# A change to a kernel

A Trainium2 kernel in raw Bass. Each change is traced through the code before it is run; then its result is given, and at the end why.

## The inputs

From the reference program:

~~~python
kernel_name = 'mk_conv_seq_d2_conv_nhwc768_r4_f8eabc'
~~~

The reference program's inputs, by name, type and shape:

~~~text
x: float32 [8, 16, 16, 192]
L0_conv_qkv_w: float32 [192, 576]
L0_conv_qkv_b: float32 [576]
L0_conv_proj_w: float32 [192, 192]
L0_conv_proj_b: float32 [192]
L0_conv_rel_pos_h: float32 [27, 16]
L0_conv_rel_pos_w: float32 [27, 16]
L0_conv_norm1_w: float32 [192]
L0_conv_norm1_b: float32 [192]
L0_conv_norm2_w: float32 [192]
L0_conv_norm2_b: float32 [192]
L0_conv_fc1_w: float32 [192, 768]
L0_conv_fc1_b: float32 [768]
L0_conv_fc2_w: float32 [768, 192]
L0_conv_fc2_b: float32 [192]
L1_conv_ln1_g: float32 [192]
L1_conv_ln1_b: float32 [192]
L1_conv_w_qkv: float32 [192, 576]
L1_conv_b_qkv: float32 [576]
L1_conv_w_proj: float32 [192, 192]
L1_conv_b_proj: float32 [192]
L1_conv_rel_pos_h: float32 [27, 16]
L1_conv_rel_pos_w: float32 [27, 16]
L1_conv_ln2_g: float32 [192]
L1_conv_ln2_b: float32 [192]
L1_conv_w_fc1: float32 [192, 768]
L1_conv_b_fc1: float32 [768]
L1_conv_w_fc2: float32 [768, 192]
L1_conv_b_fc2: float32 [192]
~~~

## The kernel

This version passes the check below. Parts that the changes do not touch are left out, as marked.

~~~python
from contextlib import ExitStack
import concourse.bass as bass
from concourse import mybir
F32 = mybir.dt.float32
F32R = mybir.dt.float32r
ALU = mybir.AluOpType
ACT = mybir.ActivationFunctionType
AX = mybir.AxisListType.X
P = 128
IMAGES, SIDE, D = 8, 16, 192
TOK = SIDE * SIDE
TILES = TOK // P
HEADS = 12
HD = D // HEADS
WS = 14
EDGE = SIDE - WS
MLP = 4 * D
MC = MLP // P
LO = D - P
QKV = 3 * D
WCOLS = 2 * D + 2 * P
GH = HEADS // 2
GF = GH * HD
GR = GH * WS
VW = HD + 1
NSEG = 3
NEG = -1.0e30
SETUP_DVE = 2 * 3
STACK_SETUP = 2 * (TILES + 1)
ZEROED = 2 + 2 + 2
COLS = 4 + 4 + MC + 2
V_LOADS = 16 * 2 * 3
W_LOADS = 16 * 2 * 5
STACK_ON_DVE = [h in (9, 10) for h in range(HEADS)]
EPS = (1e-5, 1e-6)
R_QLO, R_RHI, R_RLO, R_MASK, R_MAX = 2 * HD, 3 * HD, 3 * HD + 2 * WS, 3 * HD + 4 * WS, 3 * HD + 4 * WS + 4
KROWS = 3 * HD
LAYER_IN = ["qkv_w", "qkv_b", "proj_w", "proj_b", "fc1_w", "fc2_w", "fc2_b"]
CONSTS = ["ident", "key_rows", "query_mask", "pad_mask", "head_mask"]
def build(nc, x, layers, const, out):
    x_t = x.rearrange("b h w d -> (b h w) d").rearrange("(t p) d -> p t d", p=P)
    out_t = out.rearrange("b h w d -> (b h w) d").rearrange("(t p) d -> p t d", p=P)
    with ExitStack() as ctx:
        def sb(name, shape, dt=F32):
            return ctx.enter_context(nc.sbuf_tensor(name, shape, dt))
        def sem(name):
            return ctx.enter_context(nc.semaphore(name))
        X = sb("X", [P, IMAGES * TILES, D])
        ident = sb("ident", [P, P])
        key_rows = sb("key_rows", [P, TOK])
        query_mask = sb("query_mask", [P, TILES, 4])
        pad_mask = sb("pad_mask", [P, NSEG, TILES * HEADS])
        head_mask = sb("head_mask", [GF, GH])
        minus_half = sb("minus_half", [P, TILES])
        wqkv_in = sb("wqkv_in", [P, 2, WCOLS])
        w1_in = sb("w1_in", [P, 2, MLP])
        wqkv_hi, wqkv_lo = sb("wqkv_hi", [P, 2, WCOLS], F32R), sb("wqkv_lo", [P, 2, WCOLS], F32R)
        w1_hi, w1_lo = sb("w1_hi", [P, 2, MLP], F32R), sb("w1_lo", [P, 2, MLP], F32R)
        wp, w2, qkvb, pb, b2, columns, n1, n2, b1, rel, rel_heads, kb, kb_blocks = ([] for _ in range(13))
        for L in range(2):
            wp.append(sb(f"wp{L}", [P, 2, D]))
            w2.append(sb(f"w2{L}", [P, MC, D]))
            qkvb.append(sb(f"qkvb{L}", [P, QKV]))
            pb.append(sb(f"pb{L}", [P, D]))
            b2.append(sb(f"b2{L}", [P, D]))
            columns.append(sb(f"columns{L}", [P, COLS]))
            n1.append(columns[L][:, 0:4].rearrange("p (c w) -> p c w", c=2))
            n2.append(columns[L][:, 4:8].rearrange("p (c w) -> p c w", c=2))
            b1.append(columns[L][:, 8:8 + MC])
            rel.append(sb(f"rel{L}", [GF, 2, 2 * WS - 1]))
            rel_heads.append(sb(f"rel_heads{L}", [GF, 2, 2 * WS - 1, GH]))
            kb.append(columns[L][0:GF, 8 + MC:COLS])
            kb_blocks.append(sb(f"kb_blocks{L}", [GF, 2, GH]))
        norm_s = [sb(f"norm_s{i}", [P, TILES, 6]) for i in range(2)]
        norm_mv = [sb(f"norm_mv{i}", [P, TILES, 2]) for i in range(2)]
        norm_var = [sb(f"norm_var{i}", [P, TILES]) for i in range(2)]
# ... lines 77 to 84 left out
        RW = 2 * HEADS * WS + HEADS
# ... lines 86 to 91 left out
        v_ones = [sb(f"v_ones{i}", [P, TILES, HEADS, VW]) for i in range(2)]
# ... lines 93 to 99 left out
        row_max = sb("row_max", [P, HEADS, TILES])
        top = sb("top", [P, TILES, HEADS])
        neg_top = sb("neg_top", [P, TILES, 2, HEADS], F32R)
        neg_top_t = sb("neg_top_t", [2 * HEADS, TOK], F32R)
        pad_sum = sb("pad_sum", [P, TILES, HEADS])
        pad_out = sb("pad_out", [P, TILES, HEADS, HD])
        NP = 2
        probs = [sb(f"probs{i}", [P, 2, TOK]) for i in range(NP)]
        den = sb("den", [P, TILES, HEADS])
        att = sb("att", [P, TILES, D])
        att_t = sb("att_t", [P, 2, TOK])
        hid = sb("hid", [P, MC, TOK])
        def bank(name):
            return ctx.enter_context(nc.psum_tensor(name, [P, 512], F32))
        FB = bank("front")
        TB, QB = bank("stack_transposes"), bank("by_query")
        KB = [bank(f"by_key{i}") for i in range(2)]
        VB = bank("times_v")
        BB = [bank(f"back{i}") for i in range(2)]
        def fc1_psum(m):
            return BB[(1, 0, 1)[m // 2]][:, (m % 2) * TOK:(m % 2 + 1) * TOK]
        s_x0, s_x, s_const = sem("x0_loaded"), sem("x_loaded"), sem("const_loaded")
        s_vec, s_w, s_wx, s_wy = sem("vectors_loaded"), sem("weights_loaded"), sem("wqkv_loaded"), sem("w1_loaded")
        s_zero = sem("buffers_zeroed")
        s_setup, s_stack0 = sem("vectors_ready"), sem("stack_constants_ready")
        s_kb = sem("k_bias_scaled")
        s_wxs, s_wxh, s_wxl = sem("wqkv_scaled"), sem("wqkv_hi_done"), sem("wqkv_lo_done")
# ... lines 127 to 142 left out
        s_v = sem("v_copied")
        s_pmax, s_psub, s_pexp = sem("pad_segment_max"), sem("pad_shifted"), sem("pad_exp")
        s_psum, s_pcomb, s_pmask, s_pqb, s_ptop = (sem(n) for n in (
            "pad_segment_sum", "pad_combined", "pad_masked", "pad_with_q_bias", "pad_top"))
        s_tr = sem("stacks_transposed")
        s_sta, s_std = sem("stacks_ready_by_act"), sem("stacks_ready_by_dve")
        s_s, s_smax = sem("scores_by_query"), sem("row_max")
        s_top, s_nhi, s_nlo = sem("top"), sem("neg_top_hi"), sem("neg_top_lo")
        s_nt, s_nto, s_nd = sem("neg_top_transposed"), sem("neg_top_t_ready"), sem("neg_top_stacked")
        s_padhalf = sem("pad_sum_of_two")
        s_wsub, s_wexp, s_wmul, s_padsum, s_padout = (sem(n) for n in (
            "pad_weight_arg", "pad_weight_exp", "pad_weight", "pad_sum", "pad_out"))
        s_st, s_ex, s_av = sem("scores_by_key"), sem("probs"), sem("prob_times_v")
        s_n1, s_n2, s_att = sem("att_sums"), sem("att_reciprocal"), sem("att_normalised")
        s_at, s_ato, s_pr = sem("att_transposed"), sem("att_t_ready"), sem("projection")
        s_xb, s_xa, s_xb2 = sem("x_plus_proj_bias"), sem("x_after_attention"), sem("x_plus_fc2_bias")
        s_f1, s_ge, s_f2, s_xm = sem("fc1"), sem("gelu"), sem("fc2"), sem("x_after_mlp")
        s_out = sem("out_stored")
        def settle(eng, n):
            if not isinstance(n, int):
                eng.nop(nofuse=True)
        def x_slot(n0, n):
            return X[:, bass.ds((n - n0) * TILES, TILES), :] if not isinstance(n, int) \
                else X[:, (n - n0) * TILES:(n - n0 + 1) * TILES, :]
        def run(eng, *steps):
            def iteration(i, items):
                for slot in range(HEADS):
                    for step in steps:
                        for d in items:
                            n, L, par = i(d)
                            step(n, L, par, slot - HEADS * d)
            def static(i):
                items = [d for d in (-2, -1, 0, 1) if 0 <= i + d < 2 * IMAGES]
                iteration(lambda d: (i + d, (i + d) // IMAGES, (i + d) % 2), items)
            for i in range(-1, 3):
                static(i)
            for L in range(2):
                first = IMAGES * L + 3
                with eng.Fori(0, (IMAGES - 4) // 2, 1) as j:
                    for odd in range(2):
                        iteration(lambda d: (j * 2 + (first + odd + d), L, (first + odd + d) % 2), (-2, -1, 0, 1))
                for i in range(first + IMAGES - 4, first + IMAGES if L == 0 else 2 * IMAGES + 2):
                    static(i)
        def peeled(n):
            return isinstance(n, int)
        def from_second(n):
            return not peeled(n) or n >= 2
        block = ctx.enter_context(nc.Block())
        @block.sync
        def _(sp):
            def load_wqkv(L):
                w = layers[L]["qkv_w"]
                sp.dma_start(wqkv_in[:, 0, 0:QKV], w[0:P, :]).then_inc(s_wx, 16)
                sp.dma_start(wqkv_in[0:LO, 1, 0:QKV], w[P:D, :]).then_inc(s_wx, 16)
                sp.dma_start(wqkv_in[LO:P, 1, 0:QKV], w[P:D, :]).then_inc(s_wx, 16)
            def load_w1(L):
                w = layers[L]["fc1_w"]
                sp.dma_start(w1_in[:, 0, :], w[0:P, :]).then_inc(s_wy, 16)
                sp.dma_start(w1_in[0:LO, 1, :], w[P:D, :]).then_inc(s_wy, 16)
                sp.dma_start(w1_in[LO:P, 1, :], w[P:D, :]).then_inc(s_wy, 16)
            sp.dma_start(x_slot(0, 0), x_t[:, 0:TILES, :]).then_inc(s_x0, 16)
            load_wqkv(0)
            for name, tile in zip(CONSTS, (ident, key_rows, query_mask, pad_mask, head_mask)):
                sp.dma_start(tile[:], const[name]).then_inc(s_const, 16)
            for L in range(2):
                p = layers[L]
                sp.dma_start(qkvb[L][:, :], p["qkv_b"].unsqueeze(0).broadcast_to([P, QKV])).then_inc(s_vec, 16)
                sp.dma_start(rel[L][:, :, :], p["rel"]).then_inc(s_vec, 16)
                sp.dma_start(columns[L][:, :], p["columns"]).then_inc(s_vec, 16)
            sp.dma_start(X[:, TILES:, :], x_t[:, TILES:, :]).then_inc(s_x, 16)
            load_w1(0)
            for L in range(2):
                p = layers[L]
                for tile, name in ((pb[L], "proj_b"), (b2[L], "fc2_b")):
                    sp.dma_start(tile[:, :], p[name].unsqueeze(0).broadcast_to([P, D])).then_inc(s_w, 16)
                sp.dma_start(wp[L][:, 0, :], p["proj_w"][0:P, :]).then_inc(s_w, 16)
                sp.dma_start(wp[L][0:LO, 1, :], p["proj_w"][P:D, :]).then_inc(s_w, 16)
                sp.dma_start(w2[L][:, :, :], p["fc2_w"].rearrange("(m f) n -> f m n", f=P)).then_inc(s_w, 16)
            sp.wait_ge(s_wxl, 1)
            sp.wait_ge(s_wxh, 1)
            load_wqkv(1)
            def stack_neg_top(n, L, par, t):
                if t == 13:
                    sp.wait_ge(s_nto, n + 1)
                    settle(sp, n)
                    sp.wait_ge(s_s, HEADS * (n + 1))
                    settle(sp, n)
                    for part in range(2):
                        sp.dma_start(q_stack[par][R_MAX + part:R_MAX + part + 1, :, :].bitcast(F32),
                                     neg_top_t[part * HEADS:(part + 1) * HEADS, :].bitcast(F32)).then_inc(s_nd, 16)
            def store(n, L, par, t):
                if t == 35 and peeled(n) and n == 0:
                    sp.wait_ge(s_wyl, 1)
                    sp.wait_ge(s_wyh, 1)
                    load_w1(1)
                if t == 35 and L == 1:
                    sp.wait_ge(s_xm, n + 1)
                    settle(sp, n)
                    dst = out_t[:, bass.ds((n - IMAGES) * TILES, TILES), :] if not peeled(n) \
                        else out_t[:, (n - IMAGES) * TILES:(n - IMAGES + 1) * TILES, :]
                    sp.dma_start(dst, x_slot(IMAGES, n)).then_inc(s_out, 16)
            run(sp, stack_neg_top, store)
            sp.wait_ge(s_out, 16 * IMAGES)
        @block.gpsimd
        def _(pool):
            pool.memset(wqkv_in[:, :, QKV:WCOLS], 0.0).then_inc(s_zero, 1)
            pool.memset(minus_half[:, :], -0.5).then_inc(s_zero, 1)
            for par in range(2):
                pool.memset(v_ones[par][:, :, :, HD:VW], 1.0).then_inc(s_zero, 1)
            pool.wait_ge(s_zero, ZEROED)
            pool.wait_ge(s_const, 16 * len(CONSTS))
            def constant_rows(par):
                for a in range(TILES):
                    pool.tensor_copy(q_stack_tok[par][:, a, :, R_MASK:R_MASK + 4],
                                     query_mask[:, a, :].unsqueeze(1).broadcast_to([P, HEADS, 4])).then_inc(s_stack0, 1)
                pool.tensor_copy(k_stack[par][:, :, :],
                                 key_rows[:, :].unsqueeze(1).broadcast_to([P, HEADS, TOK])).then_inc(s_stack0, 1)
            def rstd(i, n):
                pool.wait_ge(n_var[i], n + 1)
                pool.wait_ge(n_hat[i], n)
                settle(pool, n)
                pool.tensor_tensor(norm_rstd[i][:, :], norm_var[i][:, :], minus_half[:, :],
                                   ALU.pow).then_inc(n_rstd[i], 1)
            def add_bias(L, n, bias, done):
                xs = x_slot(IMAGES * L, n)
                pool.tensor_tensor(xs, xs, bias[:, :].unsqueeze(1).broadcast_to([P, TILES, D]),
                                   ALU.add).then_inc(done, 1)
            def split_weights(L):
                pool.wait_ge(s_wx, 48 * (L + 1))
                pool.tensor_scalar(wqkv_in[:, :, D:2 * D], wqkv_in[:, :, D:2 * D], HD ** -0.5, None,
                                   ALU.mult).then_inc(s_wxs, 1)
                pool.wait_ge(s_wxs, L + 1)
                pool.wait_ge(s_qkv, 3 * IMAGES * L)
                pool.tensor_copy(wqkv_hi[:, :, :], wqkv_in[:, :, :]).then_inc(s_wxh, 1)
                pool.wait_ge(s_wxh, L + 1)
                pool.tensor_tensor(wqkv_lo[:, :, :], wqkv_in[:, :, :], wqkv_hi[:, :, :].bitcast(F32),
                                   ALU.subtract).then_inc(s_wxl, 1)
            def split_w1(L):
                pool.wait_ge(s_wy, 48 * (L + 1))
                pool.wait_ge(s_f1, MC * IMAGES * L)
                pool.tensor_copy(w1_hi[:, :, :], w1_in[:, :, :]).then_inc(s_wyh, 1)
                pool.wait_ge(s_wyh, L + 1)
                pool.tensor_tensor(w1_lo[:, :, :], w1_in[:, :, :], w1_hi[:, :, :].bitcast(F32),
                                   ALU.subtract).then_inc(s_wyl, 1)
            def biases_and_pads(n, L, par, t):
# ... lines 288 to 307 left out
                            last = pool.tensor_tensor(dst[:, :, lo:hi], src[:, :, lo:hi],
                                                      m.broadcast_to([P, 2 * HEADS, hi - lo]), ALU.subtract)
                    last.then_inc(s_psub, 1)
                if t == 2:
                    pool.wait_ge(s_qkvo, 3 * (n + 1))
                    if from_second(n):
                        pool.wait_ge(s_av, HEADS * (n - 1))
                    settle(pool, n)
                    pool.tensor_copy(v_ones[par][:, :, :, 0:HD],
                                     v_new[:, :, :].rearrange("p a (h c) -> p a h c", c=HD)).then_inc(s_v, 1)
                if t == 9:
                    pool.wait_ge(s_psum, n + 1)
                    pool.wait_ge(s_wsub, n)
# ... lines 321 to 374 left out
            def roots(n, L, par, t):
                if t == -12:
                    rstd(0, n)
                if t == 29:
                    rstd(1, n)
            run(pool, biases_and_pads, roots)
        @block.scalar
        def _(act):
            act.wait_ge(s_wxs, 1)
            act.wait_ge(s_zero, ZEROED)
            act.activation(wqkv_hi[:, :, :], wqkv_in[:, :, :], ACT.Copy).then_inc(s_wxh, 1)
            def affine(i, n, L, bank):
                act.wait_ge(n_tr[i], n + 1)
                act.wait_ge(n_hi[i], n)
                act.wait_ge(n_lo[i], n)
                act.wait_ge(s_vec, V_LOADS)
                norm = (n1, n2)[i][L]
                for c in range(2):
                    last = act.activation(xn[i][:, c, :], bank[:, c * TOK:(c + 1) * TOK], ACT.Identity,
                                          bias=norm[:, c, 1:2], scale=norm[:, c, 0:1])
                last.then_inc(n_aff[i], 1)
            def exps(n, L, par, t):
                h = t - 14
                if 0 <= h < HEADS:
                    act.wait_ge(s_st, HEADS * n + h + 1)
                    if not (peeled(n) and n == 0) or h >= NP:
                        act.wait_ge(s_av, HEADS * n + h - NP + 1)
                    act.activation(probs[h % NP][:, :, :], KB[h % 2][:, :].rearrange("p (k t) -> p k t", k=2),
                                   ACT.Exp).then_inc(s_ex, 1)
            def rel_out(w, n):
                act.wait_ge(s_rel, 2 * n + w + 1)
                act.wait_ge(s_rt, TILES * n)
                act.activation(rel_t[:, w, :, :].rearrange("p g (r c) -> p g r c", c=SIDE),
                               FB[0:GR, :].rearrange("p (g r c) -> p g r c" if w == 0 else "p (g c r) -> p g r c",
                                                     g=2, r=SIDE), ACT.Copy).then_inc(s_relo, 1)
            def chain(n, L, par, t):
                if t == -10:
                    affine(0, n, L, FB)
                if t == -5:
# ... lines 414 to 416 left out
                    act.activation(q_t[:, :, :], FB[0:GF, :].rearrange("p (g t) -> p g t", g=2),
                                   ACT.Copy).then_inc(s_qto, 1)
                if t == -4:
                    rel_out(0, n)
# ... lines 421 to 444 left out
            def stacks(n, L, par, t):
                if 0 <= t < HEADS and not STACK_ON_DVE[t]:
                    h = t
                    act.wait_ge(s_tr, HEADS * n + h + 1)
                    act.wait_ge(s_stack0, STACK_SETUP)
                    if from_second(n):
                        act.wait_ge(s_st, HEADS * (n - 2) + h + 1)
                    act.activation(q_stack[par][:, h, :], TB[:, 0:TOK], ACT.Copy)
                    act.activation(k_stack[par][0:KROWS, h, :], TB[0:KROWS, TOK:2 * TOK],
                                   ACT.Copy).then_inc(s_sta, 1)
            def neg_top_out(n, L, par, t):
                if t == 13:
                    act.wait_ge(s_nt, n + 1)
                    act.wait_ge(s_nd, 32 * n)
                    act.activation(neg_top_t[:, :], BB[1][0:2 * HEADS, 0:TOK], ACT.Copy).then_inc(s_nto, 1)
            def chain_end(n, L, par, t):
                if t == -4:
                    rel_out(1, n)
                if t == 30:
                    affine(1, n, L, BB[0])
            def gelus(n, L, par, t):
                if t == 32:
                    for m in range(MC):
                        act.wait_ge(s_f1, MC * n + 2 * (m // 2) + 2)
                        act.wait_ge(s_f2, TILES * n)
                        act.activation(hid[:, m, :], fc1_psum(m), ACT.Gelu,
                                       bias=b1[L][:, m:m + 1]).then_inc(s_ge, 1)
            run(act, neg_top_out, exps, chain, stacks, chain_end, gelus)
        @block.vector
        def _(dve):
            for par in range(2):
                dve.memset(q_stack_tok[par][:, :, :, :].bitcast(F32), 0.0).then_inc(s_zero, 1)
            dve.wait_ge(s_wx, 48)
            dve.tensor_scalar(wqkv_in[:, :, D:2 * D], wqkv_in[:, :, D:2 * D], HD ** -0.5, None,
                              ALU.mult).then_inc(s_wxs, 1)
            def setup_vectors():
                dve.wait_ge(s_vec, V_LOADS)
                dve.wait_ge(s_const, 16 * len(CONSTS))
                for l in range(2):
                    dve.tensor_scalar(qkvb[l][:, D:2 * D], qkvb[l][:, D:2 * D], HD ** -0.5, None,
# ... lines 485 to 512 left out
            def norm_hat(i, n, L):
                xs = x_slot(IMAGES * L, n)
                dve.wait_ge(n_rstd[i], n + 1)
                dve.wait_ge(n_tr[i], n)
                for a in range(TILES):
                    mean, r = norm_mv[i][:, a, 0:1], norm_rstd[i][:, a:a + 1]
                    dve.tensor_scalar(xhat[i][:, a, 0:P], xs[:, a, 0:P], mean, r, ALU.subtract, ALU.mult)
                    last = dve.tensor_scalar(
                        xhat[i][:, a, P:2 * P].rearrange("p (t f) -> p t f", t=2),
                        xs[:, a, P:D].unsqueeze(1).broadcast_to([P, 2, LO]), mean, r, ALU.subtract, ALU.mult)
                last.then_inc(n_hat[i], 1)
            def split_norm(i, n):
                dve.wait_ge(n_aff[i], n + 1)
                dve.wait_ge(s_qkv if i == 0 else s_f1, (3 if i == 0 else MC) * n)
                dve.tensor_copy(xn_hi[i][:, :, :], xn[i][:, :, :]).then_inc(n_hi[i], 1)
                dve.wait_ge(n_hi[i], n + 1)
                dve.tensor_tensor(xn_lo[i][:, :], xn[i][:, 0, :], xn_hi[i][:, 0, :].bitcast(F32), ALU.subtract)
                dve.tensor_tensor(xn_hi[i][LO:P, 1, :], xn[i][LO:P, 1, :], xn_hi[i][LO:P, 1, :].bitcast(F32),
                                  ALU.subtract).then_inc(n_lo[i], 1)
            def split_rel(n, par, a):
                dve.wait_ge(s_rto, TILES * n + a + 1)
                rows = q_stack_tok[par][:, a, :, R_RHI:R_RLO].rearrange("p h (w k) -> p w h k", w=2)
                low = q_stack_tok[par][:, a, :, R_RLO:R_MASK].rearrange("p h (w k) -> p w h k", w=2)
                src = rel_tok[:, a, 0:2 * HEADS * WS].rearrange("p (w h k) -> p w h k", w=2, k=WS)
                dve.tensor_copy(rows, src).then_inc(s_rhi, 1)
                dve.wait_ge(s_rhi, TILES * n + a + 1)
                dve.tensor_tensor(low, src, rows.bitcast(F32), ALU.subtract).then_inc(s_rlo, 1)
            def chain(n, L, par, t):
# ... lines 541 to 601 left out
                    dve.wait_ge(s_top, n)
                    dve.tensor_reduce(pad_top[:, :], pad_max[:, :, :, :].rearrange("p s a h -> p (a h) s"), AX,
                                      ALU.max).then_inc(s_ptop, 1)
                if t == 31:
                    split_norm(1, n)
                if t == 27:
                    dve.wait_ge(s_av, HEADS * (n + 1))
                    dve.wait_ge(s_padout, n + 1)
                    dve.wait_ge(s_padsum, n + 1)
                    dve.wait_ge(s_at, n)
                    dve.wait_ge(s_att, n)
                    o = VB[:, :].rearrange("p (a t) -> p a t", a=TILES)[:, :, 0:HEADS * VW] \
                        .rearrange("p a (h c) -> p a h c", c=VW)
                    a4 = att[:, :, :].rearrange("p a (h c) -> p a h c", c=HD)
                    dve.tensor_tensor(a4, o[:, :, :, 0:HD], pad_out[:, :, :, :], ALU.add)
                    dve.tensor_tensor(den[:, :, :], o[:, :, :, HD], pad_sum[:, :, :], ALU.add).then_inc(s_n1, 1)
                    dve.wait_ge(s_n1, n + 1)
                    dve.reciprocal(den[:, :, :], den[:, :, :]).then_inc(s_n2, 1)
                    dve.wait_ge(s_n2, n + 1)
                    dve.tensor_tensor(a4, a4, den[:, :, :].unsqueeze(3).broadcast_to([P, TILES, HEADS, HD]),
                                      ALU.mult).then_inc(s_att, 1)
                if t == 29:
# ... lines 624 to 626 left out
                    dve.tensor_tensor(xs, xs, BB[1][:, 0:TILES * D].rearrange("p (a d) -> p a d", d=D),
                                      ALU.add).then_inc(s_xa, 1)
                    dve.wait_ge(s_xa, n + 1)
                    norm_stats(1, n, L)
            def row_maxima(n, L, par, t):
                if 0 <= t < HEADS and STACK_ON_DVE[t]:
                    dve.wait_ge(s_tr, HEADS * n + t + 1)
                    dve.wait_ge(s_stack0, STACK_SETUP)
                    if from_second(n):
                        dve.wait_ge(s_st, HEADS * (n - 2) + t + 1)
# ... lines 637 to 681 left out
            def finish(n, L, par, t):
                if t == 35:
                    xs = x_slot(IMAGES * L, n)
                    dve.wait_ge(s_f2, TILES * (n + 1))
                    dve.wait_ge(s_xb2, n + 1)
                    dve.tensor_tensor(xs, xs, BB[0][:, 0:TILES * D].rearrange("p (a d) -> p a d", d=D),
                                      ALU.add).then_inc(s_xm, 1)
            run(dve, chain, row_maxima, chain_end, finish)
        @block.tensor
        def _(pe):
            def split_product(psum, chunks):
                for i, (lhs, rhs) in enumerate(chunks):
                    last = pe.matmul(psum, lhs, rhs, start=(i == 0), stop=(i == len(chunks) - 1))
                return last
            def norm_transposes(i, n, bank):
                pe.wait_ge(n_hat[i], n + 1)
                for c in range(2):
                    for a in range(TILES):
                        last = pe.transpose(bank[:, c * TOK + a * P:c * TOK + (a + 1) * P],
                                            xhat[i][:, a, c * P:(c + 1) * P], ident[:, :])
                last.then_inc(n_tr[i], 1)
            def xn_times(psum, a, cols):
                tok = slice(a * P, (a + 1) * P)
                return split_product(psum, [
                    (xn_hi[0][:, 0, tok], wqkv_hi[:, 0, cols]), (xn_hi[0][:, 0, tok], wqkv_lo[:, 0, cols]),
                    (xn_lo[0][:, tok], wqkv_hi[:, 0, cols]),
                    (xn_hi[0][:, 1, tok], wqkv_hi[:, 1, cols]), (xn_hi[0][:, 1, tok], wqkv_lo[:, 1, cols])])
            def front(n, L, par, t):
# ... lines 710 to 748 left out
                if t in (-3, -2):
# ... lines 750 to 763 left out
                    last.then_inc(s_rt, 1)
            def scores_by_key(n, L, par, t):
                h = t - 14
                if 0 <= h < HEADS:
                    if h == 0:
                        pe.wait_ge(s_nd, 32 * (n + 1))
                    if not (peeled(n) and n == 0) or h >= 2:
                        pe.wait_ge(s_ex, HEADS * n + h - 1)
                    for c in range(2):
                        last = pe.matmul(KB[h % 2][:, c * TOK:(c + 1) * TOK], k_stack[par][:, h, c * P:(c + 1) * P],
                                         q_stack[par][:, h, :], start=True, stop=True)
                    last.then_inc(s_st, 1)
            def times_v(n, L, par, t):
                h = t - 15
                if 0 <= h < HEADS:
                    if h == 0:
                        pe.wait_ge(s_n1, n)
                        pe.wait_ge(s_v, n + 1)
                    pe.wait_ge(s_ex, HEADS * n + h + 1)
                    for a in range(TILES):
                        for c in range(2):
                            last = pe.matmul(VB[:, a * TOK + h * VW:a * TOK + (h + 1) * VW],
                                             probs[h % NP][:, c, a * P:(a + 1) * P], v_ones[par][:, c, h, :],
                                             start=(c == 0), stop=(c == 1))
                    last.then_inc(s_av, 1)
            def evacuated(n, h):
                by_dve = sum(STACK_ON_DVE[:h + 1])
                if STACK_ON_DVE[h]:
                    pe.wait_ge(s_std, sum(STACK_ON_DVE) * n + by_dve)
                else:
                    pe.wait_ge(s_sta, (HEADS - sum(STACK_ON_DVE)) * n + h + 1 - by_dve)
            def stacks(n, L, par, t):
                h = t - 1
                if 0 <= h < HEADS:
                    evacuated(n, h)
                    if not (peeled(n) and n == 0 and h == 0):
                        pe.wait_ge(s_smax, HEADS * n + h)
                    for a in range(TILES):
                        last = pe.matmul(QB[:, a * TOK:(a + 1) * TOK], q_stack[par][:, h, a * P:(a + 1) * P],
                                         k_stack[par][:, h, :], start=True, stop=True)
                    last.then_inc(s_s, 1)
# ... lines 805 to 839 left out
            def fc1(n, L, m):
                f = slice(m * P, (m + 1) * P)
                split_product(fc1_psum(m), [
                    (w1_hi[:, 0, f], xn_hi[1][:, 0, :]), (w1_lo[:, 0, f], xn_hi[1][:, 0, :]),
                    (w1_hi[:, 0, f], xn_lo[1][:, :]),
                    (w1_hi[:, 1, f], xn_hi[1][:, 1, :]), (w1_lo[:, 1, f], xn_hi[1][:, 1, :])]).then_inc(s_f1, 1)
            def back(n, L, par, t):
                if t == 27:
                    pe.wait_ge(s_att, n + 1)
                    pe.wait_ge(s_xm, n)
                    for a in range(TILES):
                        pe.transpose(BB[0][:, a * P:(a + 1) * P], att[:, a, 0:P], ident[:, :])
                        last = pe.transpose(BB[0][0:LO, TOK + a * P:TOK + (a + 1) * P], att[:, a, P:D], ident[:, :])
                    last.then_inc(s_at, 1)
                if t == 28:
                    pe.wait_ge(s_ato, n + 1)
                    pe.wait_ge(s_w, W_LOADS)
                    pe.wait_ge(s_nto, min(n + 2, 2 * IMAGES) if peeled(n) else n + 2)
                    for a in range(TILES):
                        last = split_product(BB[1][:, a * D:(a + 1) * D], [
                            (att_t[:, 0, a * P:(a + 1) * P], wp[L][:, 0, :]),
                            (att_t[0:LO, 1, a * P:(a + 1) * P], wp[L][0:LO, 1, :])])
                    last.then_inc(s_pr, 1)
                if t in (31, 32, 33):
                    if t == 31:
                        pe.wait_ge(n_lo[1], n + 1)
                        pe.wait_ge(s_wyl, L + 1)
                        pe.wait_ge(s_xa, n + 1)
                    elif t == 32:
                        pe.wait_ge(n_aff[1], n + 1)
                    else:
                        pe.wait_ge(s_ge, MC * n + 2)
                    for m in (2 * (t - 31), 2 * (t - 31) + 1):
                        fc1(n, L, m)
                if t in (34, 35):
                    a = t - 34
                    for m in range(MC):
                        if a == 0:
                            pe.wait_ge(s_ge, MC * n + max(m + 1, 4))
                        last = pe.matmul(BB[0][:, a * D:(a + 1) * D], hid[:, m, a * P:(a + 1) * P], w2[L][:, m, :],
                                         start=(m == 0), stop=(m == MC - 1))
                    last.then_inc(s_f2, 1)
            run(pe, first, scores_by_key, stacks, transposes, times_v, front, back)
def kernel(**inputs):
    import numpy as np
    import concourse.bacc as bacc
    from concourse.bass_utils import run_bass_kernel_spmd
    nc = bacc.Bacc("TRN2", target_bir_lowering=False, num_devices=1)
    arrays = {}
    def dram(name, a):
        a = np.ascontiguousarray(a)
        arrays[name] = a
        return nc.dram_tensor(name, a.shape, mybir.dt.from_np(a.dtype), kind="ExternalInput").ap()
    names = [dict(qkv_w="L0_conv_qkv_w", qkv_b="L0_conv_qkv_b", proj_w="L0_conv_proj_w", proj_b="L0_conv_proj_b",
                  rel_h="L0_conv_rel_pos_h", rel_w="L0_conv_rel_pos_w", n1_w="L0_conv_norm1_w",
                  n1_b="L0_conv_norm1_b", n2_w="L0_conv_norm2_w", n2_b="L0_conv_norm2_b", fc1_w="L0_conv_fc1_w",
                  fc1_b="L0_conv_fc1_b", fc2_w="L0_conv_fc2_w", fc2_b="L0_conv_fc2_b"),
             dict(qkv_w="L1_conv_w_qkv", qkv_b="L1_conv_b_qkv", proj_w="L1_conv_w_proj", proj_b="L1_conv_b_proj",
                  rel_h="L1_conv_rel_pos_h", rel_w="L1_conv_rel_pos_w", n1_w="L1_conv_ln1_g", n1_b="L1_conv_ln1_b",
                  n2_w="L1_conv_ln2_g", n2_b="L1_conv_ln2_b", fc1_w="L1_conv_w_fc1", fc1_b="L1_conv_b_fc1",
                  fc2_w="L1_conv_w_fc2", fc2_b="L1_conv_b_fc2")]
    x = dram("in_x", inputs["x"])
    layers = []
    for L, of in enumerate(names):
        layer = {k: dram(f"in_{k}_{L}", inputs[of[k]]) for k in LAYER_IN}
        columns = np.zeros((P, COLS), np.float32)
        for at, name in enumerate(("n1_w", "n1_b", "n2_w", "n2_b")):
            v, at = np.asarray(inputs[of[name]]), at + 2 * (at // 2)
            columns[:, at] = v[:P]
            columns[:, at + 2] = np.tile(v[P:], 2)
        columns[:, 8:8 + MC] = np.asarray(inputs[of["fc1_b"]]).reshape(MC, P).T
        columns[:GF, 8 + MC:] = np.asarray(inputs[of["qkv_b"]])[D:2 * D].reshape(2, GF).T
        layer["columns"] = dram(f"in_columns_{L}", columns)
        rels = [np.tile(np.asarray(inputs[of[r]])[::-1].T, (GH, 1)) for r in ("rel_h", "rel_w")]
        layer["rel"] = dram(f"in_rel_{L}", np.stack(rels, axis=1))
        layers.append(layer)
    r, c = np.divmod(np.arange(TOK), SIDE)
    window = 2 * (r >= WS) + (c >= WS)
    rows = np.zeros((P, TOK), np.float32)
    t = np.arange(TOK)
    for at in (R_RHI, R_RLO):
        rows[at + r % WS, t] = 1
        rows[at + WS + c % WS, t] = 1
    rows[R_MASK + window, t] = 1
    rows[R_MAX:R_MAX + 2] = 1
    w_tile = window.reshape(TILES, P).T
    q_mask = np.where(w_tile[:, :, None] == np.arange(4), 0, NEG).astype(np.float32)
    in_seg = np.stack([np.isin(w_tile, s) for s in ((1, 3), (1, 2, 3), (2, 3))], axis=1)
    p_mask = np.repeat(np.where(in_seg, 0, NEG)[:, :, :, None], HEADS, axis=3).reshape(P, NSEG, -1).astype(np.float32)
    h_mask = (np.arange(GF)[:, None] // HD == np.arange(GH)).astype(np.float32)
    const = {k: dram("c_" + k, a) for k, a in zip(CONSTS, (np.eye(P, dtype=np.float32), rows, q_mask, p_mask, h_mask))}
    out = nc.dram_tensor("out", (IMAGES, SIDE, SIDE, D), F32, kind="ExternalOutput").ap()
    build(nc, x, layers, const, out)
    r = run_bass_kernel_spmd(nc, [arrays], core_ids=[0])
    return r.results[0]["out"]
~~~

## The check

Each version is built for the chip and then run in the instruction-level simulator with its race detector on. The run must end, and the outputs must be finite and agree with the reference within bounds. A version can fail by a data race, a semaphore race, a deadlock, NaN or inf, wrong values, a read of memory that it has not written, or a refusal by the build. The simulator fills memory that was never written with NaN and refuses most reads of bytes that still belong to an earlier tile. The race detector takes semaphore waits and drains, with what follows from them, as order. Queue order serves between TensorE's matmuls and transposes, except in the row-tile case below; on another engine it does not order a compute instruction's write after an earlier compute instruction's read, whatever the distance. It also counts as data races, when nothing orders them, two engines on one PSUM bank and 32-partition quadrant, reads included; two matmuls from different row tiles of one tiling mode into one bank and quadrant; and two Pool instructions in which different Q7 cores both read or both write the same 16 partitions, the cores being counted from each operand's start partition. A wait on an engine's compute instruction covers its earlier compute instructions. Most reads of SBUF or PSUM bytes last written under another tensor's name are refused, padding included.

## Change 1, to the kernel above

~~~diff
--- before.py
+++ after.py
@@ -22,12 +22,14 @@
 GH = HEADS // 2
 GF = GH * HD
 GR = GH * WS
-VW = HD + 1
+VW = 32
+QUAD = P // VW
+QUADS = HEADS // QUAD
 NSEG = 3
 NEG = -1.0e30
 SETUP_DVE = 2 * 3
 STACK_SETUP = 2 * (TILES + 1)
-ZEROED = 2 + 2 + 2
+ZEROED = 2 + 4 + 2
 COLS = 4 + 4 + MC + 2
 V_LOADS = 16 * 2 * 3
 W_LOADS = 16 * 2 * 5
@@ -47,13 +49,12 @@
             return ctx.enter_context(nc.semaphore(name))
         X = sb("X", [P, IMAGES * TILES, D])
         ident = sb("ident", [P, P])
-        key_rows = sb("key_rows", [P, TOK])
         query_mask = sb("query_mask", [P, TILES, 4])
         pad_mask = sb("pad_mask", [P, NSEG, TILES * HEADS])
         head_mask = sb("head_mask", [GF, GH])
         minus_half = sb("minus_half", [P, TILES])
-        wqkv_in = sb("wqkv_in", [P, 2, WCOLS])
-        w1_in = sb("w1_in", [P, 2, MLP])
+        w1_in = sb("weights_in", [P, 2, MLP])
+        wqkv_in = w1_in[:, :, 0:WCOLS]
         wqkv_hi, wqkv_lo = sb("wqkv_hi", [P, 2, WCOLS], F32R), sb("wqkv_lo", [P, 2, WCOLS], F32R)
         w1_hi, w1_lo = sb("w1_hi", [P, 2, MLP], F32R), sb("w1_lo", [P, 2, MLP], F32R)
         wp, w2, qkvb, pb, b2, columns, n1, n2, b1, rel, rel_heads, kb, kb_blocks = ([] for _ in range(13))
@@ -67,7 +68,6 @@
             n1.append(columns[L][:, 0:4].rearrange("p (c w) -> p c w", c=2))
             n2.append(columns[L][:, 4:8].rearrange("p (c w) -> p c w", c=2))
             b1.append(columns[L][:, 8:8 + MC])
-            rel.append(sb(f"rel{L}", [GF, 2, 2 * WS - 1]))
             rel_heads.append(sb(f"rel_heads{L}", [GF, 2, 2 * WS - 1, GH]))
             kb.append(columns[L][0:GF, 8 + MC:COLS])
             kb_blocks.append(sb(f"kb_blocks{L}", [GF, 2, GH]))
@@ -103,12 +103,16 @@
         neg_top_t = sb("neg_top_t", [2 * HEADS, TOK], F32R)
         pad_sum = sb("pad_sum", [P, TILES, HEADS])
         pad_out = sb("pad_out", [P, TILES, HEADS, HD])
-        NP = 2
+        NP = 6
         probs = [sb(f"probs{i}", [P, 2, TOK]) for i in range(NP)]
         den = sb("den", [P, TILES, HEADS])
         att = sb("att", [P, TILES, D])
-        att_t = sb("att_t", [P, 2, TOK])
+        for L in range(2):
+            rel.append(att[0:GF, L, 0:2 * (2 * WS - 1)].rearrange("p (w o) -> p w o", w=2))
+        av_t = sb("av_t", [P, QUADS, TOK])
         hid = sb("hid", [P, MC, TOK])
+        att_t = hid[:, 0:2, :]
+        key_rows = hid[:, 0, :]
         def bank(name):
             return ctx.enter_context(nc.psum_tensor(name, [P, 512], F32))
         FB = bank("front")
@@ -116,6 +120,12 @@
         KB = [bank(f"by_key{i}") for i in range(2)]
         VB = bank("times_v")
         BB = [bank(f"back{i}") for i in range(2)]
+        def attention_psum(a, lo, hi):
+            if lo < 2 * QUAD:
+                b = BB[0][:, :].rearrange("p (a h c) -> p a h c", a=TILES, c=VW)
+                return b[:, a, lo:hi, :]
+            b = VB[:, TOK:2 * TOK].rearrange("p (a h c) -> p a h c", a=TILES, c=VW)
+            return b[:, a, lo - 2 * QUAD:hi - 2 * QUAD, :]
         def fc1_psum(m):
             return BB[(1, 0, 1)[m // 2]][:, (m % 2) * TOK:(m % 2 + 1) * TOK]
         s_x0, s_x, s_const = sem("x0_loaded"), sem("x_loaded"), sem("const_loaded")
@@ -149,6 +159,7 @@
         s_s, s_smax = sem("scores_by_query"), sem("row_max")
         s_top, s_nhi, s_nlo = sem("top"), sem("neg_top_hi"), sem("neg_top_lo")
         s_nt, s_nto, s_nd = sem("neg_top_transposed"), sem("neg_top_t_ready"), sem("neg_top_stacked")
+        s_avo, s_avt = sem("times_v_copied"), sem("times_v_transposed")
         s_padhalf = sem("pad_sum_of_two")
         s_wsub, s_wexp, s_wmul, s_padsum, s_padout = (sem(n) for n in (
             "pad_weight_arg", "pad_weight_exp", "pad_weight", "pad_sum", "pad_out"))
@@ -203,14 +214,13 @@
             sp.dma_start(x_slot(0, 0), x_t[:, 0:TILES, :]).then_inc(s_x0, 16)
             load_wqkv(0)
             for name, tile in zip(CONSTS, (ident, key_rows, query_mask, pad_mask, head_mask)):
-                sp.dma_start(tile[:], const[name]).then_inc(s_const, 16)
+                sp.dma_start(tile if name == "key_rows" else tile[:], const[name]).then_inc(s_const, 16)
             for L in range(2):
                 p = layers[L]
                 sp.dma_start(qkvb[L][:, :], p["qkv_b"].unsqueeze(0).broadcast_to([P, QKV])).then_inc(s_vec, 16)
                 sp.dma_start(rel[L][:, :, :], p["rel"]).then_inc(s_vec, 16)
                 sp.dma_start(columns[L][:, :], p["columns"]).then_inc(s_vec, 16)
             sp.dma_start(X[:, TILES:, :], x_t[:, TILES:, :]).then_inc(s_x, 16)
-            load_w1(0)
             for L in range(2):
                 p = layers[L]
                 for tile, name in ((pb[L], "proj_b"), (b2[L], "fc2_b")):
@@ -220,7 +230,7 @@
                 sp.dma_start(w2[L][:, :, :], p["fc2_w"].rearrange("(m f) n -> f m n", f=P)).then_inc(s_w, 16)
             sp.wait_ge(s_wxl, 1)
             sp.wait_ge(s_wxh, 1)
-            load_wqkv(1)
+            load_w1(0)
             def stack_neg_top(n, L, par, t):
                 if t == 13:
                     sp.wait_ge(s_nto, n + 1)
@@ -231,9 +241,13 @@
                         sp.dma_start(q_stack[par][R_MAX + part:R_MAX + part + 1, :, :].bitcast(F32),
                                      neg_top_t[part * HEADS:(part + 1) * HEADS, :].bitcast(F32)).then_inc(s_nd, 16)
             def store(n, L, par, t):
-                if t == 35 and peeled(n) and n == 0:
+                if t == 12 and peeled(n) and n == 0:
                     sp.wait_ge(s_wyl, 1)
                     sp.wait_ge(s_wyh, 1)
+                    load_wqkv(1)
+                if t == 0 and peeled(n) and n == IMAGES:
+                    sp.wait_ge(s_wxl, 2)
+                    sp.wait_ge(s_wxh, 2)
                     load_w1(1)
                 if t == 35 and L == 1:
                     sp.wait_ge(s_xm, n + 1)
@@ -248,7 +262,8 @@
             pool.memset(wqkv_in[:, :, QKV:WCOLS], 0.0).then_inc(s_zero, 1)
             pool.memset(minus_half[:, :], -0.5).then_inc(s_zero, 1)
             for par in range(2):
-                pool.memset(v_ones[par][:, :, :, HD:VW], 1.0).then_inc(s_zero, 1)
+                pool.memset(v_ones[par][:, :, :, HD:HD + 1], 1.0).then_inc(s_zero, 1)
+                pool.memset(v_ones[par][:, :, :, HD + 1:VW], 0.0).then_inc(s_zero, 1)
             pool.wait_ge(s_zero, ZEROED)
             pool.wait_ge(s_const, 16 * len(CONSTS))
             def constant_rows(par):
@@ -256,7 +271,7 @@
                     pool.tensor_copy(q_stack_tok[par][:, a, :, R_MASK:R_MASK + 4],
                                      query_mask[:, a, :].unsqueeze(1).broadcast_to([P, HEADS, 4])).then_inc(s_stack0, 1)
                 pool.tensor_copy(k_stack[par][:, :, :],
-                                 key_rows[:, :].unsqueeze(1).broadcast_to([P, HEADS, TOK])).then_inc(s_stack0, 1)
+                                 key_rows.unsqueeze(1).broadcast_to([P, HEADS, TOK])).then_inc(s_stack0, 1)
             def rstd(i, n):
                 pool.wait_ge(n_var[i], n + 1)
                 pool.wait_ge(n_hat[i], n)
@@ -271,7 +286,8 @@
                 pool.wait_ge(s_wx, 48 * (L + 1))
                 pool.tensor_scalar(wqkv_in[:, :, D:2 * D], wqkv_in[:, :, D:2 * D], HD ** -0.5, None,
                                    ALU.mult).then_inc(s_wxs, 1)
-                pool.wait_ge(s_wxs, L + 1)
+                pool.memset(wqkv_in[:, :, QKV:WCOLS], 0.0).then_inc(s_wxs, 1)
+                pool.wait_ge(s_wxs, L + 2)
                 pool.wait_ge(s_qkv, 3 * IMAGES * L)
                 pool.tensor_copy(wqkv_hi[:, :, :], wqkv_in[:, :, :]).then_inc(s_wxh, 1)
                 pool.wait_ge(s_wxh, L + 1)
@@ -311,7 +327,7 @@
                 if t == 2:
                     pool.wait_ge(s_qkvo, 3 * (n + 1))
                     if from_second(n):
-                        pool.wait_ge(s_av, HEADS * (n - 1))
+                        pool.wait_ge(s_av, QUADS * (n - 1))
                     settle(pool, n)
                     pool.tensor_copy(v_ones[par][:, :, :, 0:HD],
                                      v_new[:, :, :].rearrange("p a (h c) -> p a h c", c=HD)).then_inc(s_v, 1)
@@ -398,7 +414,7 @@
                 if 0 <= h < HEADS:
                     act.wait_ge(s_st, HEADS * n + h + 1)
                     if not (peeled(n) and n == 0) or h >= NP:
-                        act.wait_ge(s_av, HEADS * n + h - NP + 1)
+                        act.wait_ge(s_av, QUADS * n + (h - NP) // QUAD + 1)
                     act.activation(probs[h % NP][:, :, :], KB[h % 2][:, :].rearrange("p (k t) -> p k t", k=2),
                                    ACT.Exp).then_inc(s_ex, 1)
             def rel_out(w, n):
@@ -462,6 +478,11 @@
                     rel_out(1, n)
                 if t == 30:
                     affine(1, n, L, BB[0])
+                if t in (18, 22, 26):
+                    g = (t - 18) // QUAD
+                    act.wait_ge(s_av, QUADS * n + g + 1)
+                    act.wait_ge(s_avt, n)
+                    act.activation(av_t[:, g, :], VB[:, 0:TOK], ACT.Copy).then_inc(s_avo, 1)
             def gelus(n, L, par, t):
                 if t == 32:
                     for m in range(MC):
@@ -605,16 +626,17 @@
                 if t == 31:
                     split_norm(1, n)
                 if t == 27:
-                    dve.wait_ge(s_av, HEADS * (n + 1))
+                    dve.wait_ge(s_avt, n + 1)
                     dve.wait_ge(s_padout, n + 1)
                     dve.wait_ge(s_padsum, n + 1)
                     dve.wait_ge(s_at, n)
                     dve.wait_ge(s_att, n)
-                    o = VB[:, :].rearrange("p (a t) -> p a t", a=TILES)[:, :, 0:HEADS * VW] \
-                        .rearrange("p a (h c) -> p a h c", c=VW)
                     a4 = att[:, :, :].rearrange("p a (h c) -> p a h c", c=HD)
-                    dve.tensor_tensor(a4, o[:, :, :, 0:HD], pad_out[:, :, :, :], ALU.add)
-                    dve.tensor_tensor(den[:, :, :], o[:, :, :, HD], pad_sum[:, :, :], ALU.add).then_inc(s_n1, 1)
+                    for lo, hi in ((0, 2 * QUAD), (2 * QUAD, HEADS)):
+                        o = attention_psum(slice(None), lo, hi)
+                        dve.tensor_tensor(a4[:, :, lo:hi, :], o[:, :, :, 0:HD], pad_out[:, :, lo:hi, :], ALU.add)
+                        last = dve.tensor_tensor(den[:, :, lo:hi], o[:, :, :, HD], pad_sum[:, :, lo:hi], ALU.add)
+                    last.then_inc(s_n1, 1)
                     dve.wait_ge(s_n1, n + 1)
                     dve.reciprocal(den[:, :, :], den[:, :, :]).then_inc(s_n2, 1)
                     dve.wait_ge(s_n2, n + 1)
@@ -774,17 +796,19 @@
                                          q_stack[par][:, h, :], start=True, stop=True)
                     last.then_inc(s_st, 1)
             def times_v(n, L, par, t):
-                h = t - 15
-                if 0 <= h < HEADS:
-                    if h == 0:
+                if t in (18, 22, 26):
+                    g = (t - 18) // QUAD
+                    pe.wait_ge(s_ex, HEADS * n + (g + 1) * QUAD)
+                    if g == 0:
+                        pe.wait_ge(s_v, n + 1)
                         pe.wait_ge(s_n1, n)
-                        pe.wait_ge(s_v, n + 1)
-                    pe.wait_ge(s_ex, HEADS * n + h + 1)
-                    for a in range(TILES):
-                        for c in range(2):
-                            last = pe.matmul(VB[:, a * TOK + h * VW:a * TOK + (h + 1) * VW],
-                                             probs[h % NP][:, c, a * P:(a + 1) * P], v_ones[par][:, c, h, :],
-                                             start=(c == 0), stop=(c == 1))
+                    if not (peeled(n) and n == 0 and g == 0):
+                        pe.wait_ge(s_avo, QUADS * n + g)
+                    for c in range(2):
+                        for i in range(QUAD):
+                            h = g * QUAD + i
+                            last = pe.matmul(VB[i * VW:(i + 1) * VW, 0:TOK], v_ones[par][:, c, h, :],
+                                             probs[h % NP][:, c, :], start=(c == 0), stop=(c == 1))
                     last.then_inc(s_av, 1)
             def evacuated(n, h):
                 by_dve = sum(STACK_ON_DVE[:h + 1])
@@ -844,6 +868,14 @@
                     (w1_hi[:, 0, f], xn_lo[1][:, :]),
                     (w1_hi[:, 1, f], xn_hi[1][:, 1, :]), (w1_lo[:, 1, f], xn_hi[1][:, 1, :])]).then_inc(s_f1, 1)
             def back(n, L, par, t):
+                if t == 26:
+                    pe.wait_ge(s_avo, QUADS * (n + 1))
+                    pe.wait_ge(s_xm, n)
+                    for g in range(QUADS):
+                        for a in range(TILES):
+                            last = pe.transpose(attention_psum(a, g * QUAD, (g + 1) * QUAD),
+                                                av_t[:, g, a * P:(a + 1) * P], ident[:, :])
+                    last.then_inc(s_avt, 1)
                 if t == 27:
                     pe.wait_ge(s_att, n + 1)
                     pe.wait_ge(s_xm, n)
@@ -879,7 +911,7 @@
                         last = pe.matmul(BB[0][:, a * D:(a + 1) * D], hid[:, m, a * P:(a + 1) * P], w2[L][:, m, :],
                                          start=(m == 0), stop=(m == MC - 1))
                     last.then_inc(s_f2, 1)
-            run(pe, first, scores_by_key, stacks, transposes, times_v, front, back)
+            run(pe, first, scores_by_key, times_v, stacks, transposes, front, back)
 def kernel(**inputs):
     import numpy as np
     import concourse.bacc as bacc
~~~

### Trace

1. The diff in order.
 - Constants: VW 17 to 32, QUAD 4, QUADS 3, ZEROED 8.
 - SBUF: `wqkv_in` becomes a view of `w1_in`, `rel[L]` a view of `att`, `att_t` and `key_rows` views of `hid`. NP goes from 2 to 6. `av_t` is new.
 - PSUM: `attention_psum` maps heads 0-7 to BB[0] and heads 8-11 to VB columns 256-511.
 - Semaphores: `s_avo` and `s_avt` are new.
 - sync: `load_w1(0)` comes after the layer-0 split, `load_wqkv(1)` at n=0 t=12, `load_w1(1)` at n=8 t=0.
 - gpsimd: two memsets per `v_ones`, a memset in `split_weights`, and an `s_av` rescale.
 - scalar: `exps` waits on the new `s_av` counts, and three VB copies are added.
 - vector: the t=27 block reads the transposed result.
 - tensor: `times_v` works in groups of four heads, `back` gains t=26, and the step order changes.

2. Zero counts. gpsimd gives 1 (weights pad) + 1 (minus_half) + 2*2 (`v_ones`), vector gives 2. The total is 8 = ZEROED. Columns 16 and 17..31 of `v_ones` are filled by the memsets and 0..15 by the t=2 copy, so all 32 stationary columns are written before `s_v`.

3. Can the shared weight buffer be overwritten early? WCOLS is 640 of 768 columns. `load_w1(0)` follows `sp.wait_ge(s_wxl, 1)` and `sp.wait_ge(s_wxh, 1)`, the same guard that let `load_wqkv(1)` overwrite these bytes before. `load_wqkv(1)` waits `s_wyl` 1 and `s_wyh` 1. Pool's layer-1 scaling and memset wait `s_wx` 96, which follows that DMA, so the memset is ordered after the w1 reads. `s_wxs`: 1 from setup, then scale gives 2 and memset gives 3; the wait is L+2 = 3, so both are finished. `load_w1(1)` waits `s_wxl` 2 and `s_wxh` 2. The pad columns that fc1 data destroyed are zeroed again by the new memset.

4. Do the sync waits hang? n=8 t=0 is in static iteration i=8 (range 7..10), so n is an int and the branch runs. The qkv of n=8 needs the layer-1 split before t=0, and `split_w1(1)` waits `s_f1` 48, met only by n=7 t=33, which is n=8 t=21: the load is issued by then. n=0 t=12 is iteration 1 slot 0, ahead of `stack_neg_top` in slot 1. If the layer-0 split of `w1_in` ran only late in item 0, after something that needs item 0's scores, this would close a cycle. The layer-0 split of `w1_in` sits in left-out lines; the printed lines show no cycle. This stays a residual risk.

5. `att_t` in `hid`. Old readers are the fc2 matmuls of n-1 at t=34 and t=35, the last of them at t=23 of n. The `att` transposes at n t=27 come later on the tensor queue and matmuls complete in order, so `s_at` n+1 covers them; the copy needs that result (its exact wait is left out). In the other direction gelu waits `s_f1` MC*n+2, from matmuls after the projection at t=28, so reads of `att_t` are over. `key_rows` is read only by `constant_rows`; scalar and vector wait `s_stack0` before their stack copies, long before t=28. All are one tensor name.

6. `rel` in `att`. It occupies partitions 0..95, rows L, 54 floats of 192. The first write of `att` is item 0 t=27 behind `s_avt` 1. The readers are in left-out `setup_vectors`; for both layers the loads are awaited by `V_LOADS`. The rel products of item 0 depend on that setup, and t=27 depends on item 0's scores. No printed line lets an earlier writer in.

7. Grouped matmuls. Output is `VB[i * VW:(i + 1) * VW, 0:TOK]`, starts 0, 32, 64, 96, M=32, K=128, N=256. These are column tiles, legal starts, one row tile. For c=0 each quadrant gets start=True, for c=1 it accumulates. The Trainium skill's PSUM page states that `first_mm` clears bits per bank and written quadrant, so quadrant 1's start does not disturb quadrant 0. Math: keys in chunk c contract, giving v transposed times probabilities, row 16 the denominator.

8. Probability slots. h=0 of n: (0-6)//4 = -2, wait 3n-1; slot 0 was last used by head 6 of n-1, group 1, done at 3(n-1)+2 = 3n-1. h=2: -1, wait 3n; head 8, group 2. h=6: 3n+1, head 0. h=9: 3n+1, head 3. h=10 and 11: 3n+2, heads 4 and 5. All match. `v_ones` on Pool: 3(n-1) means item n-2 is finished.

9. Does the group schedule stall? Group 0 at t=18 needs `s_ex` 12n+4, from t=14..17. exp 6 at t=20 needs group 0. Group 1 at t=22 needs exps up to t=21 and `s_avo` 3n+1 from scalar t=18. exp 10 at t=24 needs group 1. Group 2 at t=26 needs exp 11 at t=25. On tensor, `times_v` now precedes `stacks`, `transposes` and `front`; scalar's copy follows its own exps, chain and stacks, whose producers all precede `back`. Tensor `back` t=26 then waits `s_avo` 3(n+1). Scalar's exp of n+1 (t=14) needs `scores_by_key`, earlier in that slot. No cycle.

10. VB conflicts. Scalar reads VB after `s_av` 3n+g+1; the next group waits `s_avo` 3n+g; the t=26 transposes wait `s_avo` 3n+3. Vector reads the upper half after `s_avt` n+1. Group 0 of n+1 waits `s_n1` n+1, whose increment is on the last of the four reading additions. Item 0 skips only the trivial wait.

11. BB[0] conflicts. Transposes at t=26 wait `s_xm` n, so vector's final read for n-1 is over, and gelu's reads of the bank preceded its fc2. Vector's two reads are finished before `s_att`, which tensor awaits before overwriting BB[0] at t=27. neg_top uses BB[1].

12. `av_t` reuse: scalar waits `s_avt` n before rewriting; reads of n wait for all three `s_avo`. Layout: transposing [128, 128] gives tokens by (4 heads, 32). Heads 0-3 and 4-7 of tile a sit at a*256 + h*32; heads 8-11 at 256 + a*128 in VB. The vector slices [P,2,8,16] and [P,2,4,16] match `a4` and `pad_out`. The output AP has three dims against a 2-D input, 128 contiguous floats; legal for the hardware.

13. Removed waits: vector's `s_av` 12(n+1) is replaced by `s_avt`, later on the same queue. Any `s_av` wait in left-out lines is not guessed. Space: minus 1024+5120+432+2048 = 8624 bytes, plus 2880+8192+3072 = 14144, net +5520. The total cannot be formed because tensors are left out.

14. Weighing: no certain fault is found. The riskiest new access is the tensor write into BB[0] at t=26, closed by `pe.wait_ge(s_xm, n)`. Residual risks are the hidden position of the layer-0 split of `w1_in` and SBUF room. A pass is forecast.

Verdict before the run: it passes the check (chance of passing: 77 in 100).

### Result

The version passed the check.

## Why change 1 passed

A near version failed with a data race:

~~~text
RaceCondition: Single-core race (core 0)
WRITE(probs0) without proper synchronization with prior op READ(probs0) which is PE instruction #411, but this WRITE is only synchronized with PE instructions through #408.
Prior Instruction I-6095 :  PE Matmult out=[dt.float32@times_v_set+32768:[[512, 32], [1, 256]]] in=[dt.float32@probs0_set:[[512, 128], [1, 256]], dt.float32@v_ones0_set+320:[[768, 128], [1, 32]]] start_tensor_calc=True stop_tensor_calc=False tile_size=(128, 32) tile_position=(0, 64) 
[cut]
~~~

From that version to this one:

~~~diff
--- before.py
+++ after.py
@@ -69,5 +69,4 @@
             n2.append(columns[L][:, 4:8].rearrange("p (c w) -> p c w", c=2))
             b1.append(columns[L][:, 8:8 + MC])
-            rel.append(sb(f"rel{L}", [GF, 2, 2 * WS - 1]))
             rel_heads.append(sb(f"rel_heads{L}", [GF, 2, 2 * WS - 1, GH]))
             kb.append(columns[L][0:GF, 8 + MC:COLS])
@@ -105,8 +104,10 @@
         pad_sum = sb("pad_sum", [P, TILES, HEADS])
         pad_out = sb("pad_out", [P, TILES, HEADS, HD])
-        NP = 5
+        NP = 6
         probs = [sb(f"probs{i}", [P, 2, TOK]) for i in range(NP)]
         den = sb("den", [P, TILES, HEADS])
         att = sb("att", [P, TILES, D])
+        for L in range(2):
+            rel.append(att[0:GF, L, 0:2 * (2 * WS - 1)].rearrange("p (w o) -> p w o", w=2))
         av_t = sb("av_t", [P, QUADS, TOK])
         hid = sb("hid", [P, MC, TOK])
~~~

The easiest place to break is reuse of a `probs` slot across items. The guard `act.wait_ge(s_av, QUADS * n + (h - NP) // QUAD + 1)` assumes that the slot's last reader is head `h - NP`, counted through item boundaries. `probs[h % NP]` makes that true only when NP divides HEADS. With `NP = 6`, head 0 of n reuses slot 0 after head 6 of n-1, in group 1, finished at 3n-1. The wait asks exactly 3n-1.

The near version had `NP = 5`. The guard still gives 3n-1 for head 0, but slot 0 was last read by head 10 of n-1, in group 2, finished only at 3n. The message names that reader: `probs0_set`, `v_ones0_set+320` (320 = 10 * 32, c=0) and `tile_position=(0, 64)` (i=2). The writer is likely the exp of head 0 in the next item. Tensor issues that head's two score matmuls and then group 2, whose third matmul is head 10. "Through #408" with the read at #411 therefore fits the `s_st` wait being the newest order. The numbering is inferred.

The deciding rule is the code's slot arithmetic, with the checker's demand for a wait between reader and writer. Moving `rel` into `att` likely only made room for the sixth buffer.

The trace in hindsight. The forecast was right. Step 8 decided it: it recomputed the wait and the last reader for heads 0 and 2 across the item boundary and for heads 6, 9, 10 and 11 inside an item. Heads 1 (3n-1, head 7) and 5 (3n, head 11) agree as well. It did not state that 12 must be a multiple of NP, the fact on which the near version failed. Steps 4, 5, 6 and 13 rest partly on left-out lines: where the layer-0 split of `w1_in` runs, the `att_t` copy's wait, the readers of `rel`, and the space total. The result settles the doubts of step 14 for the checker: no hang arises from the place of the layer-0 split of `w1_in`, and the tensors fit. A chip run is not run.

To carry over. When a ring of buffers is indexed by `h % NP` inside each item but guarded by a count that reaches back `NP` heads across items, check that NP divides the heads per item. Then compare wait and last reader for the first heads of the next item, with the count rounded to the new group size.
